# A change to a kernel

A Trainium2 kernel in Tile for eight cores. Each change is traced through the code before it is run; then its result is given, and at the end why.

## The inputs

From the reference program:

~~~python
kernel_name = 'mk_macaron_d1_jaxref_r4_628b62'
_drawn_inputs = setup_float32
def setup_float32(seed: int=0):
    np.random.seed(seed)
    _w = jnp.asarray
    def _L0_attn_setup():
        import jax, jax.numpy as jnp
        import numpy as np
        N_HEAD = 16
        EPS = 1e-05
        ROPE_BASE = 10000.0
        key = jax.random.key(0)
        ks = jax.random.split(key, 6)
        B, T, C = (2, 512, 256)
        s = 0.02
        return {'x': jax.random.normal(ks[0], (B, T, C), dtype=jnp.float32), 'wq': jax.random.normal(ks[1], (C, C), dtype=jnp.float32) * s, 'wk': jax.random.normal(ks[2], (C, C), dtype=jnp.float32) * s, 'wv': jax.random.normal(ks[3], (C, C), dtype=jnp.float32) * s, 'wproj': jax.random.normal(ks[4], (C, C), dtype=jnp.float32) * s, 'g_rms': jnp.ones((C // N_HEAD,), dtype=jnp.float32)}
    _L0_attn_in = _L0_attn_setup()
    def _L0_ffn_setup():
        import jax, jax.numpy as jnp
        import numpy as np
        D_MODEL = 256
        EXPERT_DIM = 1024
        N_EXPERTS = 8
        CAP_FACTOR = 0.5
        key = jax.random.key(0)
        ks = jax.random.split(key, 7)
        inp = {'input': jax.random.normal(ks[0], (4, 1024, D_MODEL), dtype=jnp.float32), 'w_switch': jax.random.normal(ks[1], (D_MODEL, N_EXPERTS), dtype=jnp.float32) * 0.02, 'b_switch': jnp.zeros((N_EXPERTS,), jnp.float32), 'w1': jax.random.normal(ks[2], (N_EXPERTS, D_MODEL, EXPERT_DIM), dtype=jnp.float32) * 0.02, 'b1': jnp.zeros((N_EXPERTS, EXPERT_DIM), jnp.float32), 'w2': jax.random.normal(ks[3], (N_EXPERTS, EXPERT_DIM, D_MODEL), dtype=jnp.float32) * 0.02, 'b2': jnp.zeros((N_EXPERTS, D_MODEL), jnp.float32)}
        return inp
    _L0_ffn_in = _L0_ffn_setup()
    _d = {'L0_attn_x': _L0_attn_in['x'], 'L0_attn_wq': _L0_attn_in['wq'], 'L0_attn_wk': _L0_attn_in['wk'], 'L0_attn_wv': _L0_attn_in['wv'], 'L0_attn_wproj': _L0_attn_in['wproj'], 'L0_attn_g_rms': _L0_attn_in['g_rms'], 'L0_ffn_w_switch': _L0_ffn_in['w_switch'], 'L0_ffn_b_switch': _L0_ffn_in['b_switch'], 'L0_ffn_w1': _L0_ffn_in['w1'], 'L0_ffn_b1': _L0_ffn_in['b1'], 'L0_ffn_w2': _L0_ffn_in['w2'], 'L0_ffn_b2': _L0_ffn_in['b2']}
    _x0 = _d['L0_attn_x']
    _d['L0_attn_x'] = jax.random.normal(jax.random.fold_in(jax.random.key(0), 1), (8, 1024, 256), dtype=_x0.dtype)
    del _x0
    return _d
def setup_float32(seed=0):
    import zlib
    import numpy as np
    out = dict(_drawn_inputs(seed))
    spreads = {'L0_attn_g_rms': (1.0, 0.6),
     'L0_ffn_b_switch': (0.0, 0.1),
     'L0_ffn_b1': (0.0, 0.1),
     'L0_ffn_b2': (0.0, 0.1)}
    factors = {'L0_attn_wq': 4.119, 'L0_attn_wk': 4.151, 'L0_attn_wv': 2.873}
    for name, (base, spread) in spreads.items():
        noise = np.random.default_rng([zlib.crc32(name.encode()), seed]).standard_normal(out[name].shape)
        drawn = base * np.exp(spread * noise) if base else spread * noise
        out[name] = jnp.asarray(drawn.astype(out[name].dtype))
    for name, factor in factors.items():
        out[name] = (out[name] * factor).astype(out[name].dtype)
    return out
def setup_inputs():
    return {k: jnp.asarray(v).astype(jnp.bfloat16) for k, v in setup_float32(0).items()}
~~~

## The kernel

This version passes the check below. Parts that the changes do not touch are left out, as marked.

~~~python
import numpy as np
import ml_dtypes
import concourse.tile as tile
import concourse.bass as bass
from concourse.libnrt import CoreAddress, logical_to_physical_core_id
from concourse.replica_groups import get_dma_mask_from_physical
from concourse import mybir
BF = mybir.dt.bfloat16
F32 = mybir.dt.float32
F16 = mybir.dt.float16
I32 = mybir.dt.int32
ACT = mybir.ActivationFunctionType
OP = mybir.AluOpType
AX = mybir.AxisListType
ET = mybir.EngineType
CH = 512
TOK = 1024
CAP = 512
EPS = 1e-5
SUM_MAX = 1e30
SUM_MIN = 1e-30
def input_shard_spec():
    return {"L0_attn_x": (("core_a", "core_b", "hbm"), None, None)}
# ... lines 24 to 26 left out
    def rb(a):
        u = a.astype(np.float32).view(np.uint32)
        u = ((u + 0x7FFF + ((u >> 16) & 1)) & 0xFFFF0000).astype(np.uint32)
        return u.view(np.float32)
# ... lines 31 to 37 left out
def kernel(tc, ins, outs):
# ... lines 39 to 43 left out
    tri = (p[:, None] < p[None, :]).astype(np.float32)
    blk16 = ((p[:, None] // 16) == (p[None, :] // 16)).astype(np.float32) / 16.0
    gsel = (p[:, None] == (p[None, :] % 16)).astype(np.float32)
    gswp = (p[:, None] == ((p[None, :] + 8) % 16)).astype(np.float32)
    bfc = np.concatenate([ident, tri, np.ones((128, 128), np.float32), blk16, gsel, gswp], axis=1)
    misc = np.zeros((128, 32), np.float32)
# ... lines 50 to 53 left out
    misc[:, 6:8] = -500.0 * (1.0 - misc[:, 4:6])
    misc[:, 8:16] = np.arange(8)[None, :]
    f32c = np.concatenate([ident, misc], axis=1)
    cos16, sin16 = _rope_tables()
    pidm = (np.arange(8)[None, :] < np.arange(8)[:, None]).astype(np.float32)
    t_bfc = nc.inline_tensor(bfc.astype(ml_dtypes.bfloat16), name="c_bf")
    t_f32 = nc.inline_tensor(f32c, name="c_f32")
    t_rope = nc.inline_tensor(np.tile(np.concatenate([cos16, sin16], axis=1), (8, 1)).astype(ml_dtypes.bfloat16), name="c_rope")
    t_pid = nc.inline_tensor(pidm, name="c_pid")
    from contextlib import ExitStack
    with ExitStack() as ctx:
        cp = ctx.enter_context(tc.tile_pool(name="const", bufs=1))
        wp = ctx.enter_context(tc.tile_pool(name="work", bufs=1))
        rp = ctx.enter_context(tc.tile_pool(name="rot", bufs=2))
        psum = {}
        def psum_pool(name, banks):
            if psum:
                psum["stack"].close()
            psum["stack"] = ExitStack()
            psum["pool"] = psum["stack"].enter_context(tc.tile_pool(name=name, bufs=1, space=bass.MemoryType.PSUM))
            psum["banks"] = banks
        psum_pool("psum_head", 8)
        def sbig():
            return psum["pool"].tile([128, 2, 512], F32, tag="s", bufs=2, name="s")
        def fps(dtype=F32, shape=(128, 512)):
            return psum["pool"].tile(list(shape), dtype, tag="f", bufs=psum["banks"], name="f")
        def ops():
            return psum["pool"].tile([128, 512], F32, tag="o", bufs=1, name="o")
        def xps(ex):
            return fps()[:]
        x_sb = cp.tile([128, 8, 256], BF, name="x_sb")
        cbf = cp.tile([128, 768], BF, name="cbf")
# ... lines 86 to 89 left out
        wsw = cp.tile([128, 2, 8], BF, name="wsw")
        nc.sync.dma_start(out=wsw[:], in_=ins["L0_ffn_w_switch"][:].rearrange("(k p) e -> p k e", p=128))
        cf = cp.tile([128, 160], F32, name="cf")
        nc.sync.dma_start(out=cf[:], in_=t_f32[:])
        bsw = cp.tile([128, 8], F32, name="bsw")
        nc.gpsimd.dma_start(out=bsw[:], in_=ins["L0_ffn_b_switch"][:].partition_broadcast(128))
        nc.scalar.preload_act_table_set("natural_log_exp_and_others")
        b2p = cp.tile([128, 256], BF, name="b2p")
        nc.gpsimd.memset(b2p[:], 0.0)
        nc.scalar.dma_start(out=b2p[0:8], in_=ins["L0_ffn_b2"][:, :])
        gz = cp.tile([128, 1], BF, name="gz")
        nc.gpsimd.memset(gz[:], 0.0)
        nc.scalar.dma_start(out=gz[0:16, :], in_=ins["L0_attn_g_rms"][:].rearrange("(d o) -> d o", o=1))
        fp = ctx.enter_context(tc.tile_pool(name="ffn", bufs=1))
        mid = ctx.enter_context(tc.tile_pool(name="mid", bufs=1))
        attention = ExitStack()
        ap = attention.enter_context(tc.tile_pool(name="att", bufs=1))
        qk = ap.tile([128, 2, 1024], BF, name="qk")
        kmt = ap.tile([128, 2, 2, 1024], BF, name="kmt")
        km = [kmt[:, i] for i in range(2)]
        va = ap.tile([128, 8, 16, 32], BF, name="va")
        early = ExitStack()
        ep = early.enter_context(tc.tile_pool(name="early", bufs=1))
        b1s = ep.tile([128, 1024], BF, name="b1s")
        nc.gpsimd.memset(b1s[:], 0.0)
        nc.scalar.dma_start(out=b1s[0:8], in_=ins["L0_ffn_b1"][:, :])
        w1 = cp.tile([128, 8, 2, 1024], BF, name="w1")
        w2 = cp.tile([128, 8, 8, 256], BF, name="w2")
        wnat = ep.tile([128, 4, 2, 256], BF, name="wnat")
        rope = cp.tile([128, 2048], BF, name="rope")
        for e in range(8):
            nc.sync.dma_start(out=w1[:, e], in_=ins["L0_ffn_w1"][e].rearrange("(k p) h -> p k h", p=128))
            nc.sync.dma_start(out=w2[:, e], in_=ins["L0_ffn_w2"][e].rearrange("(p m) d -> p m d", m=8))
            if e == 0:
                for i, nm in enumerate(("wq", "wk", "wv", "wproj")):
                    nc.sync.dma_start(out=wnat[:, i], in_=ins["L0_attn_" + nm][:].rearrange("(b p) c -> p b c", p=128))
                nc.sync.dma_start(out=rope[:], in_=t_rope[:])
        pid = nc.gpsimd.partition_id()
        pmask = cp.tile([1, 8], F32, name="pmask")
        nc.gpsimd.dma_start(out=pmask[:], in_=t_pid[bass.ds(pid, 1), :])
        identb, trib, onesb, blkb, gselb, gswpb = (cbf[:, i * 128:(i + 1) * 128] for i in range(6))
        identf = cf[:, 0:128]
# ... lines 132 to 135 left out
        epsc = cp.tile([128, 1], F32, name="epsc")
        nc.vector.memset(epsc[:], EPS)
        ones_w = cp.tile([128, 8], BF, name="ones_w")
        nc.vector.memset(ones_w[:], 1.0)
        onesh = cp.tile([128, 128], F16, name="onesh")
        nc.vector.memset(onesh[:], 1.0)
        onesf = cp.tile([128, 1], F32, name="onesf")
        nc.vector.memset(onesf[:], 1.0)
        ones1f = cp.tile([1, 128], F32, name="ones1f")
        nc.vector.memset(ones1f[:], 1.0)
        iotaT = cp.tile([128, CH], F16, name="iotaT")
        nc.gpsimd.iota(iotaT[:], [[1, CH]], base=0, channel_multiplier=0, allow_small_or_imprecise_dtypes=True)
        wswf = cp.tile([128, 2, 8], F32, name="wswf")
        nc.vector.tensor_copy(wswf[:], wsw[:])
# ... lines 150 to 152 left out
        csw = cp.tile([128, 8], F32, name="csw")
        nc.vector.tensor_copy(csw[:], pc[:, 0:8])
        def drain(gen):
            while True:
                try:
                    next(gen)
                except StopIteration as stop:
                    return stop.value
        def sorted_buffers(pool, pool1=None, xs0=None):
            d = dict(pool=pool)
            d["xs"] = ([xs0] if xs0 is not None else []) + [pool.tile([128, 2, 2 * CH], BF, name=f"xsc{c}") for c in range(xs0 is not None, 2)]
            d["pool1"] = pool1 = pool1 or pool
            d["perm"] = [(pool, "perm0"), (pool1, "perm1")] if xs0 is None else [(mid, "perm1"), (pool, "perm0")]
            d["ys"] = [(pool, pool1)[c].tile([128, 2, 2 * CH], BF, name=f"ysc{c}") for c in range(2)]
            d["ye"] = [pool.tile([128, 2, 2 * CH], BF, name=f"ye{i}") for i in range(2)]
            for t in d["ye"]:
                nc.gpsimd.memset(t[:], 0.0)
            for t in d["xs"][xs0 is not None:]:
                nc.vector.memset(t[:, :, CH:2 * CH], 0.0)
            return d
        buf_a = sorted_buffers(ep, mid)
        nc.gpsimd.memset(va[:], 1.0)
        xln = wp.tile([128, 8, 256], BF, name="xln")
        x1e = wp.tile([128, 8, 272], F32, name="x1")
        x2e = wp.tile([128, 8, 272], F32, name="x2")
        x1, x2 = x1e[:, :, 0:256], x2e[:, :, 0:256]
        nc.gpsimd.memset(x1e[:, :, 264:272], 0.0)
        b1c = cp.tile([128, 8, 8], F32, name="b1c")
        b2c = cp.tile([128, 2, 8], F32, name="b2c")
        wT = cp.tile([128, 3, 2, 256], BF, name="wT")
        wS = cp.tile([128, 2, 2, 256], BF, name="wS")
        wpT = cp.tile([128, 4, 272], BF, name="wpT")
        gcol = cp.tile([128, 2], F32, name="gcol")
        def bias_prep(wq):
            pb = fps(dtype=BF, shape=(128, 1024))
            for m in range(8):
                nc.tensor.transpose(pb[:, m * 128:(m + 1) * 128], b1s[:].rearrange("p (c m) -> p m c", m=8)[:, m, :], identb)
            nc.vector.tensor_copy(b1c[:], pb[:].rearrange("p (m c) -> p m c", c=128)[:, :, 0:8])
            pb = fps(dtype=BF, shape=(128, 256))
            for k in range(2):
                nc.tensor.transpose(pb[:, k * 128:(k + 1) * 128], b2p[:, k * 128:(k + 1) * 128], identb)
            nc.vector.tensor_copy(b2c[:], pb[:].rearrange("p (k c) -> p k c", c=128)[:, :, 0:8])
        def weight_prep(wq):
            for i in range(3):
                for kc in range(2):
# ... lines 198 to 201 left out
                    if i < 2:
                        v = wT[:, i, kc, :].rearrange("p (h t d) -> p h t d", t=2, d=8)
                        o = wS[:, i, kc, :].rearrange("p (h t d) -> p h t d", t=2, d=8)
                        nc.gpsimd.tensor_copy(o[:, :, 0, :], v[:, :, 1, :])
                        nc.gpsimd.tensor_copy(o[:, :, 1, :], v[:, :, 0, :])
            pg = fps()
            nc.tensor.matmul(pg[:, 0:1], lhsT=gselb, rhs=gz[:], start=True, stop=True)
# ... lines 209 to 212 left out
        wpp = ep.tile([128, 2, 4, 4, 32], BF, name="wpp")
        def spread_projection():
            nc.gpsimd.memset(wpp[:], 0.0)
            for ob in range(2):
                for a in range(2):
                    for b in range(2):
                        v = wnat[:, 3, ob, a * 128:(a + 1) * 128].rearrange("p (r b d) -> p r b d", b=2, d=16)
                        nc.gpsimd.tensor_copy(wpp[:, ob, a * 2 + b, :, 0:16], v[:, :, b, :])
        def projection_prep():
            for g in range(4):
# ... lines 223 to 236 left out
        def moments(src, nb):
            st = rp.tile([128, nb, 6], F32, tag="ln_st", name="ln_st", padded_shape=[128, 8, 6])
            mv = rp.tile([128, nb, 2], F32, tag="ln_mv", name="ln_mv", padded_shape=[128, 8, 2])
# ... lines 240 to 246 left out
            rstd = rp.tile([128, nb], F32, tag="ln_rstd", name="ln_rstd", padded_shape=[128, 8])
            lnv = rp.tile([128, nb], F32, tag="ln_lnv", name="ln_lnv", padded_shape=[128, 8])
            nc.scalar.activation(lnv[:], mv[:, :, 1], ACT.Ln, bias=epsc[:, 0:1])
            nc.scalar.activation(rstd[:], lnv[:], ACT.Exp, scale=-0.5)
            yield
            return mv, rstd
        def normal(src, nb, mv, rstd, out_bf, ex):
            if ex:
                nmr = rp.tile([128, nb], F32, tag="ln_nmr", name="ln_nmr", padded_shape=[128, 8])
                nc.vector.scalar_tensor_tensor(nmr[:], mv[:, :, 0], -1.0, rstd[:], op0=OP.mult, op1=OP.mult)
            for b in range(nb):
                if ex:
                    nc.scalar.activation(out_bf[:, b, :], src[:, b, :], ACT.Identity, bias=nmr[:, b:b + 1], scale=rstd[:, b:b + 1])
                else:
                    nc.vector.tensor_scalar(
                        out_bf[:, b, :], src[:, b, :], mv[:, b, 0:1], rstd[:, b:b + 1], op0=OP.subtract, op1=OP.mult)
            yield
        def products(src, c, exact_bf16, ex):
            dt = BF if exact_bf16 else F32
            pl = psum["pool"].tile([128, 32], F32, tag="f", bufs=psum["banks"], name="pl", padded_shape=[128, 512])
            w = wsw if exact_bf16 else wswf
            for h in range(0, 4, 2):
                xT = fp.tile([128, 512], dt, tag="xT", name="xT", bufs=2, padded_shape=[128, 1024 if exact_bf16 else 512])
                pt = fps(dtype=dt, shape=(128, 512))
                ptv = pt[:].rearrange("p (b k t) -> p b k t", b=2, k=2)
                for b in range(2):
                    for k in range(2):
                        nc.tensor.transpose(ptv[:, b, k, :], src[:, 4 * c + h + b, k * 128:(k + 1) * 128],
                                            identb if exact_bf16 else identf)
                (nc.scalar.copy if ex else nc.vector.tensor_copy)(xT[:], pt[:])
                yield
                for b in range(2):
# ... lines 279 to 281 left out
            yield
            return pl
        def logits(src, c, products_of, L, ex):
            nb, b0 = 4, 4 * c
            src, xl = src[:, b0:b0 + nb, :], xln[:, b0:b0 + nb, :]
            mv, rstd = yield from moments(src, nb)
            S = [128, nb, 8]
            def t8(nm, dtype=F32):
                return rp.tile(S, dtype, name=nm, bufs=2)
            l1 = t8("r_l1")
            nc.vector.tensor_tensor(l1[:], csw[:].unsqueeze(1).to_broadcast(S), mv[:, :, 0:1].to_broadcast(S), op=OP.mult)
            l2 = t8("r_l2")
            products_of(l2[:], l1[:])
            l3 = t8("r_l3")
            nc.vector.tensor_tensor(l3[:], l2[:], rstd[:].unsqueeze(2).to_broadcast(S), op=OP.mult)
            nc.vector.tensor_tensor(L[:, b0:b0 + nb, :], l3[:], bsw[:].unsqueeze(1).to_broadcast(S), op=OP.add)
            yield
            yield from normal(src, nb, mv, rstd, xl, ex)
        def less(pl):
            return lambda to, l1: nc.vector.tensor_tensor(to, pl[:].rearrange("p (b e) -> p b e", e=8), l1, op=OP.subtract)
        def both(src, c, exact_bf16, L, ex):
            pl = yield from products(src, c, exact_bf16, ex)
            yield from logits(src, c, less(pl), L, ex)
        hi, lo = xln[:, 0:4], xln[:, 4:8]
        def split(c):
            nc.gpsimd.tensor_copy(hi, x1[:, 4 * c:4 * c + 4, :])
            nc.gpsimd.tensor_tensor(lo, x1[:, 4 * c:4 * c + 4, :], hi, op=OP.subtract)
            yield
        def raw_products(c):
            xT = []
            for t in (hi, lo):
# ... lines 313 to 319 left out
                xT.append(fp.tile([128, 1024], BF, tag="xT", name="xT", bufs=2))
# ... lines 321 to 334 left out
        def second_logits(c, ex):
            t = x2e[:, 4 * c:4 * c + 4]
            def products_of(to, l1):
                nc.vector.tensor_tensor(to, t[:, :, 264:272], l1, op=OP.subtract)
                nc.vector.tensor_tensor(to, t[:, :, 256:264], to, op=OP.add)
            yield from logits(x2, c, products_of, Lb, ex)
        def routing(tag):
            return dict(oh=wp.tile([128, 8, 8], BF, name="oh" + tag), slot=wp.tile([128, 8], F32, name="slot" + tag),
                        off=wp.tile([128, 2, 2, 8], F32, name="off" + tag), ti=wp.tile([1, 32], I32, name="ti" + tag),
                        tot=wp.tile([128, 8], F32, name="tot" + tag))
        def route(r, L, c):
            S = [128, 4, 8]
            L, oh, slot, off, ti = L[:, 4 * c:4 * c + 4, :], r["oh"][:, 4 * c:4 * c + 4, :], r["slot"][:, 4 * c:4 * c + 4], r["off"], r["ti"]
            def t8(nm, dtype=F32, shape=S):
                return rp.tile(shape, dtype, name=nm, bufs=2)
# ... lines 350 to 353 left out
            cand = t8("r_cand")
            nc.vector.scalar_tensor_tensor(cand[:], lt[:], 64.0, iota8.unsqueeze(1).to_broadcast(S), op0=OP.mult, op1=OP.add)
            best = t8("r_best", shape=[128, 4])
            nc.vector.tensor_reduce(best[:], cand[:], axis=AX.X, op=OP.min)
# ... lines 358 to 372 left out
            s2 = t8("r_s2")
            nc.vector.tensor_tensor(s2[:], prv, oh, op=OP.mult)
            nc.vector.tensor_reduce(slot, s2[:], axis=AX.X, op=OP.add)
            nc.vector.tensor_copy(off[:, c], pr[:, 32:48].rearrange("p (i e) -> p i e", e=8))
            nc.vector.tensor_copy(ti[:, 8 + 8 * c:16 + 8 * c], off[0:1, c, 0, :])
            if c == 0:
                nc.vector.tensor_copy(ti[:, 24:32], off[0:1, 0, 1, :])
            else:
                nc.vector.tensor_tensor(r["tot"][:], off[:, 0, 1, :], off[:, 1, 1, :], op=OP.add)
                nc.vector.tensor_scalar(ti[:, 0:8], r["tot"][0:1, :], 1.0, float(CH), op0=OP.max, op1=OP.min)
            yield
        why = "counts of tokens, clamped to the chunk by the routing"
        def w1t(e, k, m):
            return w1[:, e, k, :].rearrange("p (c m) -> p m c", m=8)[:, m, :]
        def load_regs(ap, engines, lo, hi):
            return nc.values_load_multi_w_load_instructions(ap, engines=engines, min_val=lo, max_val=hi,
                                                            skip_runtime_bounds_check_because=why)[1]
        def counts(r):
            ti = r["ti"]
            wid = load_regs(ti[0:1, 0:8], (ET.DVE, ET.PE, ET.Activation), 1, CH)
            offs = [load_regs(ti[0:1, 8 + 8 * c:16 + 8 * c], (ET.DVE, ET.Pool), 0, CH) for c in range(2)]
            w0 = load_regs(ti[0:1, 24:32], (ET.DVE, ET.Pool), 0, CH)
            r["regs"] = wid, offs, w0
        def slot_diagonals(r, d, c):
            if c == 0:
                r["dg"] = d["pool"].tile([128, 8, 128], F16, name="dg", bufs=1)
            for b in range(4 * c, 4 * c + 4):
                nc.gpsimd.tensor_scalar(r["dg"][:, b, :], identf, r["slot"][:, b:b + 1], None, op0=OP.mult)
        def sort(r, d, c, ex):
            pool, tag = d["perm"][c]
            perm = pool.tile([128, 4, CH], BF, tag=tag, name="perm", bufs=1)
            for b in range(4):
                nc.vector.tensor_scalar(perm[:, b, :], iotaT[:], r["slot"][:, 4 * c + b:4 * c + b + 1], None, op0=OP.is_equal)
                if b % 2:
                    yield
            for k in range(2):
                ps = fps()
                for b in range(4):
                    nc.tensor.matmul(ps[:], lhsT=xln[:, 4 * c + b, k * 128:(k + 1) * 128], rhs=perm[:, b, :],
                                     start=(b == 0), stop=(b == 3))
                (nc.scalar.copy if k and ex else nc.vector.tensor_copy)(d["xs"][c][:, k, 0:CH], ps[:])
                yield
        def experts(r, d):
# ... lines 416 to 419 left out
            def set_shapes(e):
                s_pe, s_v, s_a = nc.tensor.shape_register(e), nc.vector.shape_register(e), nc.scalar.shape_register(e)
                nc.tensor.move_shape([s_pe], [[(1, wid[e])]])
                nc.vector.move_shape([s_v], [[(1, wid[e])]])
                if ex:
                    nc.scalar.move_shape([s_a], [[(1, wid[e])]])
                sh.append((s_pe, s_v, s_a))
            xes, hTs = {}, {}
            def gather(e):
                xe = xes[e] = pool.tile([128, 2, 2 * CH], BF, tag="xe", name="xe", bufs=2)
                nc.vector.tensor_copy(xe[:, :, 0:CH], xs[0][:, :, bass.ds(offs[0][e], CH)])
                nc.vector.tensor_copy(xe[:, :, bass.ds(w0[e], CH)], xs[1][:, :, bass.ds(offs[1][e], CH)])
            def stage1(e):
# ... lines 433 to 435 left out
                hT = hTs[e] = fp.tile([128, 8, CH], BF, tag="hT", name="hT", bufs=2)
                for m in range(8):
                    ph = xps(ex)
                    for k in range(2):
                        nc.tensor.matmul(ph[:, 0:CH].shape_from_register(s_pe), lhsT=w1t(e, k, m),
                                         rhs=xe[:, k, 0:CH].shape_from_register(s_pe), start=(k == 0), stop=(k == 1))
                    if ex and m != 6:
                        nc.scalar.activation(hT[:, m, :].shape_from_register(s_a), ph[:, 0:CH].shape_from_register(s_a),
                                             ACT.Relu, bias=b1c[:, m, e:e + 1])
                    else:
                        nc.vector.tensor_scalar(hT[:, m, :].shape_from_register(s_v), ph[:, 0:CH].shape_from_register(s_v),
                                                b1c[:, m, e:e + 1], 0.0, op0=OP.add, op1=OP.max)
                    if m % 4 == 3:
                        yield
            def stage2(e):
# ... lines 451 to 453 left out
                for dblk in range(2):
                    py = xps(ex)
                    for m in range(8):
                        nc.tensor.matmul(py[:, 0:CH].shape_from_register(s_pe),
                                         lhsT=w2[:, e, m, dblk * 128:(dblk + 1) * 128],
                                         rhs=hT[:, m, :].shape_from_register(s_pe), start=(m == 0), stop=(m == 7))
                    if ex and dblk == 0 and e % 2:
                        nc.scalar.activation(ye[:, dblk, 0:CH].shape_from_register(s_a), py[:, 0:CH].shape_from_register(s_a),
                                             ACT.Identity, bias=b2c[:, dblk, e:e + 1])
                    else:
                        nc.vector.tensor_scalar(ye[:, dblk, 0:CH].shape_from_register(s_v), py[:, 0:CH].shape_from_register(s_v),
                                                b2c[:, dblk, e:e + 1], None, op0=OP.add)
                    if dblk == 0:
                        yield
                (nc.gpsimd if e < 6 else nc.vector).tensor_copy(yo[0][:, :, bass.ds(offs[0][e], CH)], ye[:, :, 0:CH])
                nc.gpsimd.tensor_copy(yo[1][:, :, bass.ds(offs[1][e], CH)], ye[:, :, bass.ds(w0[e], CH)])
                yield
            gather(0)
            yield
            for e in range(9):
                if e < 7:
                    gather(e + 1)
                a = stage1(e) if e < 8 else iter(())
                b = stage2(e - 1) if e else iter(())
                next(a, None)
                next(b, None)
                yield
                next(a, None)
                next(b, None)
                yield
        def unsort_prep(r, d):
# ... lines 485 to 487 left out
            for c in range(2):
                psl = fps()
                nc.tensor.matmul(psl[:], lhsT=onesh[:], rhs=dg[:, 4 * c:4 * c + 4, :].rearrange("p b t -> p (b t)"), start=True, stop=True)
                srow = pool.tile([128, CH], F16, name="srow", bufs=1)
                nc.scalar.copy(srow[:], psl[:])
                yield
                permT = d["perm"][c][0].tile([128, 4, CH], BF, tag=d["perm"][c][1], name="permT", bufs=1)
                r["permT"].append(permT)
                for j in range(4):
                    nc.vector.tensor_scalar(permT[:, j, :], srow[:], pcol[j], None, op0=OP.is_equal)
                yield
        def unsort(r, d, c, emit, act):
            permT, yc, pool = r["permT"][c], d["ys"][c], d["pool"]
            ys = (pool, d["pool1"])[c].tile([128, 4, 256], BF, name="yst", tag=f"yst{c}", bufs=1)
            for h in range(0, 4, 2):
                pt = fps(dtype=BF, shape=(128, 2, 256))
                for j in range(2):
                    for k in range(2):
                        nc.tensor.transpose(pt[:, j, k * 128:(k + 1) * 128], yc[:, k, (h + j) * 128:(h + j + 1) * 128], identb)
                (nc.scalar.copy if act and h else nc.vector.tensor_copy)(ys[:, h:h + 2, :], pt[:])
            yield
            for b in range(4):
# ... lines 510 to 516 left out
        def send_counts(r, tag):
            every = wp.tile([1, 8, 8], F32, name="every" + tag)
            with tc.collective(replica_groups=[list(range(8))], shared_outs=[every[:]], sems=1) as cc:
                (recv,) = cc.sems
                cc.remote_dma_broadcast_einops(every[:], r["tot"][0:1, :], remote_sem=recv, repeat="R p f -> S p R f")
                yield
                cc.wait_inc(recv, 16, acquire=[every[:]])
            yield every
        def keep_half(r, every, tag):
            em = rp.tile([1, 8, 8], F32, name="em", bufs=1)
            nc.vector.tensor_tensor(em[:], every[:], pmask[:].unsqueeze(2).to_broadcast([1, 8, 8]), op=OP.mult)
            b0 = rp.tile([1, 8], F32, name="b0", bufs=1)
            nc.vector.tensor_reduce(b0[:], em[:].rearrange("p r e -> p e r"), axis=AX.X, op=OP.add)
            pb = fps()
            nc.tensor.matmul(pb[:, 0:8], lhsT=ones1f[:], rhs=b0[:], start=True, stop=True)
            base = rp.tile([128, 8], F32, name="base", bufs=1)
# ... lines 533 to 535 left out
            b2 = rp.tile([128, 2, 8], F32, name="bb", bufs=1)
            nc.vector.tensor_tensor(b2[:], base[:].unsqueeze(1).to_broadcast([128, 2, 8]), off[:, :, 0, :], op=OP.subtract)
            nc.vector.tensor_tensor(b2[:, 1, :], b2[:, 1, :], off[:, 0, 1, :], op=OP.add)
            k2 = rp.tile([128, 2, 4, 8], F32, name="k2", bufs=1)
            nc.vector.tensor_tensor(k2[:], r["oh"][:].rearrange("p (c b) e -> p c b e", c=2),
                                    b2[:].unsqueeze(2).to_broadcast([128, 2, 4, 8]), op=OP.mult)
            pos = rp.tile([128, 8], F32, name="pos", bufs=1)
            nc.vector.tensor_reduce(pos[:], k2[:].rearrange("p c b e -> p (c b) e"), axis=AX.X, op=OP.add)
            nc.vector.tensor_tensor(pos[:], pos[:], r["slot"][:], op=OP.add)
            hk = r["hk"] = wp.tile([128, 8], F32, name="hk" + tag)
            nc.vector.tensor_scalar(hk[:], pos[:], float(CAP), 0.5, op0=OP.is_lt, op1=OP.mult)
            yield
        bias_prep(ep)
        La = wp.tile([128, 8, 8], F32, name="La")
        ra = routing("a")
        pls = [drain(products(x_sb, c, True, True)) for c in range(2)]
        for c in range(2):
            drain(logits(x_sb, c, less(pls[c]), La, True))
            drain(route(ra, La, c))
        later = []
        phase = [0]
        busy = [0]
        def together(mains, *fills):
            fills = list(fills)
            left = len(fills)
            with tc.manual_schedule(engines={ET.PE, ET.DVE, ET.Activation, ET.Pool}):
                for main in mains:
                    phase[0] += 1
                    main, need = main if isinstance(main, tuple) else (main, 0)
                    while fills and left - len(fills) < need:
                        drain(fills.pop(0))
                    for _ in main:
                        if later:
                            later.pop(0)()
                        while fills:
                            try:
# ... lines 572 to 576 left out
                phase[0] += 1
                while later:
                    later.pop(0)()
                for f in fills:
                    drain(f)
        def delay(n):
            for _ in range(n):
                yield
# ... lines 585 to 591 left out
        def fill(r, d, tag, to, src, *more):
            sent = send_counts(r, tag)
            next(sent)
            yield from unsort_prep(r, d)
            for m in more:
                yield from m
            every = next(sent)
            drain(sent)
            yield
            yield from keep_half(r, every, tag)
            yield from skip_half(r, tag, to, src)
        def skip_half(r, tag, to, src):
            hd = wp.tile([128, 8], F32, name="hd" + tag)
            nc.vector.tensor_scalar(hd[:], r["hk"][:], -1.0, 0.5, op0=OP.mult, op1=OP.add)
            for g in range(8):
                nc.vector.scalar_tensor_tensor(to[:, g, :], xln[:, g, :], hd[:, g:g + 1], src[:, g, :], op0=OP.mult, op1=OP.add)
                if g % 2:
                    yield
        def emit1(g, py):
            nc.vector.scalar_tensor_tensor(x1[:, g, :], py, ra["hk"][:, g:g + 1], x1[:, g, :], op0=OP.mult, op1=OP.add)
        together([experts(ra, buf_a)], delay(1), fill(ra, buf_a, "a", x1, x_sb, projection_prep()))
        def inputs(hf, ex, xa, xaT):
            src = x1[:, 4 * hf:4 * hf + 4, :]
            mv, rstd = yield from moments(src, 4)
            if ex:
                yield from normal(src[:, 0:2], 2, mv[:, 0:2], rstd[:, 0:2], xa[:, 0:2], False)
                yield from normal(src[:, 2:4], 2, mv[:, 2:4], rstd[:, 2:4], xa[:, 2:4], True)
            else:
                yield from normal(src, 4, mv, rstd, xa, False)
            for k in range(2):
                pt = fps(dtype=BF)
                for b in range(4):
                    nc.tensor.transpose(pt[:, b * 128:(b + 1) * 128], xa[:, b, k * 128:(k + 1) * 128], identb)
                (nc.scalar.copy if ex and k else nc.vector.tensor_copy)(xaT[:, k, :], pt[:, 0:512])
                yield
        def heads(hf, i, a, xaT, temps, ex=False):
# ... lines 628 to 636 left out
            nc.scalar.activation(sq, p0[:, 0:512], ACT.Square)
            nc.vector.tensor_tensor(t1, p0[:, 0:512], rope[:, hf * 512:hf * 512 + 512], op=OP.mult)
            nc.vector.tensor_tensor(t2, p1[:, 0:512], rope[:, 1024 + hf * 512:1024 + hf * 512 + 512], op=OP.mult)
            yield 1
            pm = fps()[:]
            nc.tensor.matmul(pm[:, 0:512], lhsT=blkb, rhs=sq, start=True, stop=True)
            nc.scalar.activation(lnm, pm[:, 0:512], ACT.Ln, bias=epsc[:, 0:1])
            if ex and i:
                rrs = [rr, sq]
                for b in range(2):
                    nc.scalar.activation(rrs[b], lnm, ACT.Exp, scale=-0.5, bias=off_mask[b])
            else:
                nc.scalar.activation(rr, lnm, ACT.Exp, scale=-0.5)
            nc.vector.tensor_tensor(t1, t1, t2, op=OP.add)
            yield 1
            if i == 0:
                nc.vector.tensor_tensor(qk[:, a, hs], t1, rr, op=OP.mult)
            elif ex:
                for b in range(2):
                    nc.vector.tensor_tensor(km[b][:, a, hs], t1, rrs[b], op=OP.mult)
            else:
                for b in range(2):
                    nc.vector.scalar_tensor_tensor(km[b][:, a, hs], t1, par[b], rr, op0=OP.mult, op1=OP.mult)
            yield
        def values_of(hf, xaT):
            for kb in range(4):
                pv = fps()
                for kc in range(2):
                    nc.tensor.matmul(pv[:, 0:256], lhsT=xaT[:, kc, kb * 128:(kb + 1) * 128], rhs=wT[:, 2, kc, :],
                                     start=(kc == 0), stop=(kc == 1))
                nc.vector.tensor_copy(va[:, 4 * hf + kb, :, 0:16], pv[:, 0:256].rearrange("p (h d) -> p h d", d=16))
                if kb % 2:
                    yield 1
        def first_temps():
            g = fp.tile([128, 8, CH], BF, tag="hT", name="hT", bufs=2)
            ln = fp.tile([128, 512], F32, tag="xT", name="lnm", bufs=2)
            return g[:, 0], g[:, 1], g[:, 2], g[:, 3], ln[:]
        def temps():
            def t(nm, bufs=1):
                return ar.tile([128, 512], BF, name=nm, bufs=bufs)[:]
            return t("sq"), t("t1", 2), t("t2"), t("rr"), ar.tile([128, 512], F32, name="lnm", tag="dn")[:]
        first = x2e[:].rearrange("p b d -> p (b d)").bitcast(BF)[:, 0:4 * CH].rearrange("p (a c) -> p a c", c=CH)
        xa0, xaT0 = first[:, 0:2].rearrange("p a (b d) -> p (a b) d", d=256), first[:, 2:4]
        def qkv_second():
            xa = ar.tile([128, 4, 256], BF, name="xa")
            xaT = ar.tile([128, 2, 512], BF, name="xaT")
            yield from inputs(1, False, xa, xaT)
            for i in (1, 0):
                for a in range(2):
                    yield from heads(1, i, a, xaT, temps)
            yield from values_of(1, xaT)
        shuf = [16 + (i % 16) for i in range(32)]
        def attend(q0, nq, kbs, finish):
            per = 512 // nq
            units = [(g, s) for g in range(4) for s in range(0, len(kbs), per)]
            Ps, po = {}, {}
            def scores(u, rp2):
                g, s0 = u
                a, b = g // 2, g % 2
                if rp2 == 0:
                    Ps[u] = ar.tile([128, 4, 512], BF, name="P", tag="P", bufs=3)
                P = Ps[u]
                s = sbig()
                for j in range(2):
                    r = rp2 * 2 + j
                    sl = slice(32 * r, 32 * r + 32)
                    for i in range(per):
                        kb = kbs[s0 + i]
                        nc.tensor.matmul(s[:, j, i * nq:(i + 1) * nq], lhsT=km[b][sl, a, kb * 128:(kb + 1) * 128],
                                         rhs=qk[sl, a, q0:q0 + nq], start=True, stop=True, tile_position=(32 * r, 0))
                nc.scalar.activation(P[:, 2 * rp2:2 * rp2 + 2, :], s[:], ACT.Exp, scale=0.25)
            def values(u):
                g, s0 = u
                a, b = g // 2, g % 2
                if s0 == 0:
                    po[g] = ops()
                P = Ps.pop(u)
                for i in range(per):
                    kb = kbs[s0 + i]
                    for r in range(4):
                        h = 8 * a + 2 * r + b
                        nc.tensor.matmul(po[g][32 * r:32 * r + 32, 0:nq], lhsT=va[:, kb, h, :], rhs=P[:, r, i * nq:(i + 1) * nq],
                                         start=(s0 + i == 0), stop=(s0 + i == len(kbs) - 1), tile_position=(0, 32 * r))
                if s0 + per >= len(kbs):
                    finish(g, po.pop(g))
            for i, u in enumerate(units):
                scores(u, 0)
                yield
                scores(u, 1)
                if i:
                    values(units[i - 1])
                yield
            values(units[-1])
        def store_partial(g, po):
            nc.vector.tensor_copy(osum[:, g, :], po[:])
        yTs = {}
        def normalise(q0, nq, partial):
            def f(g, po):
                if g == 0:
                    yTs[q0] = fp.tile([128, 8, CH], BF, tag="hT", name="yT", bufs=2)
                yT = yTs[q0]
                osb = ar.tile([128, 512], F32, name="osb", tag="osb", bufs=2)
                if partial:
                    nc.vector.tensor_tensor(osb[:, 0:nq], po[:, 0:nq], osum[:, g, 0:nq], op=OP.add)
                else:
                    nc.vector.tensor_copy(osb[:, 0:nq], po[:, 0:nq])
                dn = ar.tile([128, 512], F32, name="dn", tag="dn")
                at = g + 4 * (q0 // 512)
                def extremes():
                    nc.vector.tensor_reduce(sums[:, 0, at:at + 1], dn[:, 0:nq], axis=AX.X, op=OP.max)
                    nc.vector.tensor_reduce(sums[:, 1, at:at + 1], dn[:, 0:nq], axis=AX.X, op=OP.min)
                if g == 3 and not partial:
                    ln = fp.tile([128, 512], F32, tag="xT", name="lns", bufs=2)
                    halves = [slice(i, i + 256) for i in range(0, nq, 256)]
                    for h in halves:
                        nc.vector.stream_shuffle(dn[:, h], osb[:, h], shuf)
                        nc.scalar.activation(ln[:, h], dn[:, h], ACT.Ln)
                        nc.scalar.activation(ln[:, h], ln[:, h], ACT.Exp, scale=-1.0)
                    extremes()
                    for h in halves:
                        nc.vector.tensor_tensor(yT[:, g, h], osb[:, h], ln[:, h], op=OP.mult)
                    return
                later.append(lambda: nc.vector.stream_shuffle(dn[:, 0:nq], osb[:, 0:nq], shuf))
                later.append(extremes)
                for i in range(0, nq, 128):
                    later.append(lambda i=i: nc.vector.reciprocal(dn[:, i:i + 128], dn[:, i:i + 128]))
                later.append(lambda: nc.vector.tensor_tensor(yT[:, g, 0:nq], osb[:, 0:nq], dn[:, 0:nq], op=OP.mult))
            return f
        def project(q0, nq, after):
            while phase[0] <= after or later:
                yield
            yT = yTs[q0]
            for tb in range(nq // 128):
                blk = q0 // 128 + tb
                pr = fps()
                for g in range(4):
                    nc.tensor.matmul(pr[:, 0:272], lhsT=yT[:, g, tb * 128:(tb + 1) * 128], rhs=wpT[:, g, :],
                                     start=(g == 0), stop=(g == 3))
                nc.vector.tensor_tensor(x2e[:, blk, :], pr[:, 0:272], x1e[:, blk, :], op=OP.add)
                yield 1
        drain(unsort(ra, buf_a, 0, emit1, True))
        drain(inputs(0, True, xa0, xaT0))
        for i in (1, 0):
            drain(heads(0, i, 0, xaT0, first_temps, True))
        early.close()
        ar = attention.enter_context(tc.tile_pool(name="attr", bufs=1))
        osum = fp.tile([128, 8, CH], BF, tag="hT", name="osum", bufs=2)
        sums = ar.tile([128, 2, 8], F32, name="sums")
        psum_pool("psum_att", 3)
        start = phase[0]
        Lb = wp.tile([128, 8, 8], F32, name="Lb")
        rb = routing("b")
        xs0 = buf_a["ys"][1]
        def early_sort(ex):
            yield from second_logits(0, ex)
            yield from route(rb, Lb, 0)
            nc.gpsimd.memset(xs0[:, :, CH:2 * CH], 0.0)
            yield from sort(rb, dict(xs=[xs0], perm=[(mid, "perm1")]), 0, ex)
        together([attend(0, 512, [0, 1, 2, 3], store_partial), (attend(0, 512, [4, 5, 6, 7], normalise(0, 512, True)), 6),
                  attend(512, 512, list(range(8)), normalise(512, 512, False))],
                 values_of(0, xaT0), heads(0, 1, 1, xaT0, temps), heads(0, 0, 1, xaT0, temps), unsort(ra, buf_a, 1, emit1, False), split(0), qkv_second(), raw_products(0), project(0, 512, start + 2), raw_products(1), early_sort(False))
        psum_pool("psum_tail", 8)
        drain(project(512, 512, 0))
        def with_maximum():
            yT = fp.tile([128, 8, CH], BF, tag="hT", name="yT", bufs=2)
            kv = fp.tile([128, 8, CH], BF, tag="hT", name="kv", bufs=2)
            ks = kv[:, 0:2].rearrange("p x c -> p (x c)")
            vs = kv[:, 4:6].rearrange("p x (y d) -> p (x y) d", d=128)
            qs = yT[:, 4, 0:128]
            with tc.For_i(0, 8) as blk:
                with tc.For_i(0, 2) as a, tc.For_i(0, 2) as b:
# ... lines 808 to 812 left out
                    for r in range(4):
                        sl = slice(32 * r, 32 * r + 32)
                        s2 = [fps(), fps()]
                        m = rp.tile([128, 3], F32, name="rowmax", bufs=2)
                        P = ar.tile([128, 4, 512], BF, name="P", tag="P", bufs=3)
                        PT = ar.tile([128, 4, 512], BF, name="P", tag="P", bufs=3)
# ... lines 819 to 823 left out
                        nc.vector.tensor_tensor(m[:, 2:3], m[:, 0:1], m[:, 1:2], op=OP.max)
                        nc.vector.tensor_scalar(m[:, 2:3], m[:, 2:3], -0.25, None, op0=OP.mult)
                        for i in range(2):
                            nc.scalar.activation(P[:, i, :], s2[i][:], ACT.Exp, scale=0.25, bias=m[:, 2:3])
# ... lines 828 to 834 left out
                    osb = ar.tile([128, 512], F32, name="osb", tag="osb", bufs=2)
                    dn = ar.tile([128, 512], F32, name="dn", tag="dn")
                    nc.vector.tensor_copy(osb[:, 0:128], po[:, 0:128])
                    nc.vector.stream_shuffle(dn[:, 0:128], osb[:, 0:128], shuf)
                    nc.vector.reciprocal(dn[:, 0:128], dn[:, 0:128])
                    nc.vector.tensor_tensor(yT[:].rearrange("p g t -> p (g t)")[:, bass.ds(a * 1024 + b * 512, 128)], osb[:, 0:128], dn[:, 0:128], op=OP.mult)
                pr = fps()
                for g in range(4):
                    nc.tensor.matmul(pr[:, 0:272], lhsT=yT[:, g, 0:128], rhs=wpT[:, g, :], start=(g == 0), stop=(g == 3))
                at = bass.ds(blk * 272, 272)
                nc.vector.tensor_tensor(x2e[:].rearrange("p b d -> p (b d)")[:, at], pr[:, 0:272], x1e[:].rearrange("p b d -> p (b d)")[:, at], op=OP.add)
        ext = rp.tile([128, 4], F32, name="ext", bufs=1)
        nc.vector.tensor_reduce(ext[:, 0:1], sums[:, 0, :], axis=AX.X, op=OP.max)
        nc.vector.tensor_reduce(ext[:, 1:2], sums[:, 1, :], axis=AX.X, op=OP.min)
        nc.vector.tensor_scalar(ext[:, 2:3], ext[:, 0:1], SUM_MAX, None, op0=OP.is_gt)
        nc.vector.scalar_tensor_tensor(ext[:, 3:4], ext[:, 1:2], SUM_MIN, ext[:, 2:3], op0=OP.is_lt, op1=OP.add)
        pe = fps()
        nc.tensor.matmul(pe[0:1, 0:1], lhsT=ext[:, 3:4], rhs=onesf[:], start=True, stop=True)
        unsafe = rp.tile([1, 1], I32, name="unsafe", bufs=1)
# ... lines 854 to 863 left out
        lp = ctx.enter_context(tc.tile_pool(name="late", bufs=1))
# ... lines 865 to 870 left out
        def emit2(g, z):
            nc.vector.scalar_tensor_tensor(x3[:, g, :], z, rb["hk"][:, g:g + 1], x2[:, g, :], op0=OP.mult, op1=OP.add)
        pid_s = nc.sync.partition_id()
        PIECE = 2
        pieces = 8 // PIECE
        allx = [x1e[:].rearrange("p b d -> p (b d)").bitcast(BF)[:, 0:4096].rearrange("p (r c) -> p r c", r=8)]
        allx += [lp.tile([128, 8, PIECE * 256], BF, name=f"allx{i}")[:] for i in range(1, pieces)]
        def assemble(cc, i):
            blocks = slice(PIECE * i, PIECE * (i + 1))
            mine = x3[:, blocks, :].rearrange("p b d -> p (b d)")
            for arm in tc.SwitchCoreId([ET.Pool], n=128):
                rank = arm.logical % 8
                first = arm.logical - rank
                def route_to(src, dst):
                    a, b = (logical_to_physical_core_id(c, arm.node_id_4) for c in (src, dst))
                    return CoreAddress.from_physical(b), get_dma_mask_from_physical(a, b)
                if rank:
                    to, mask = route_to(arm.logical, first)
                    cc.remote_dma(allx[i][:, rank, :], mine, remote_sem=cc.sems[i], pid=to.pnc, routing_id=to.rid, dma_engine_mask=mask)
                else:
                    if i == 0:
                        cc.wait_entry_barrier(synchronizes=allx)
                    n = sum(bin(route_to(first + r, first)[1]).count("1") for r in range(1, 8))
                    cc.wait_inc(cc.sems[i], n, acquire=[allx[i]])
            with tc.If(pid_s == 0):
                for r in range(8):
                    src = allx[i][:, r, :].rearrange("p (b d) -> p b d", d=256) if r else x3[:, blocks, :]
                    nc.sync.dma_start(out=out_d[r, PIECE * 128 * i:PIECE * 128 * (i + 1)].rearrange("(b p) d -> p b d", p=128), in_=src)
        together([experts(rb, buf_b)], delay(1), fill(rb, buf_b, "b", x2, x2))
        with tc.collective(replica_groups=[list(range(8))], shared_outs=allx, sems=pieces) as cc:
            for c in range(2):
                rest = unsort(rb, buf_b, c, emit2, True)
                next(rest)
                for i in range(pieces // 2):
                    for _ in range(PIECE):
                        next(rest, None)
                    assemble(cc, pieces // 2 * c + i)
                drain(rest)
        psum["stack"].close()
~~~

## The check

Each version is built for the chip and then run in the instruction-level simulator with its race detector on. The run must end, and the outputs must be finite and agree with the reference within bounds. A version can fail by a data race, a semaphore race, a deadlock, NaN or inf, wrong values, a read of memory that it has not written, or a refusal by the build. The simulator fills memory that was never written with NaN and refuses most reads of bytes that still belong to an earlier tile. Tile gives a tile its slot at its first write; tiles of one tag take their slots in the order in which the code first writes them, while other ready work may be reordered; a deadlock over slots is found when the kernel is built.

## Change 1, to the kernel above

~~~diff
--- before.py
+++ after.py
@@ -730,6 +730,7 @@
         def store_partial(g, po):
             nc.vector.tensor_copy(osum[:, g, :], po[:])
         yTs = {}
+        RECIPROCAL = 0x7EF311C7
         def normalise(q0, nq, partial):
             def f(g, po):
                 if g == 0:
@@ -741,6 +742,8 @@
                 else:
                     nc.vector.tensor_copy(osb[:, 0:nq], po[:, 0:nq])
                 dn = ar.tile([128, 512], F32, name="dn", tag="dn")
+                rz = ar.tile([128, 512], F32, name="rz")
+                rt = ar.tile([128, 512], F32, name="rt")
                 at = g + 4 * (q0 // 512)
                 def extremes():
                     nc.vector.tensor_reduce(sums[:, 0, at:at + 1], dn[:, 0:nq], axis=AX.X, op=OP.max)
@@ -758,6 +761,17 @@
                     return
                 later.append(lambda: nc.vector.stream_shuffle(dn[:, 0:nq], osb[:, 0:nq], shuf))
                 later.append(extremes)
+                if partial or g < 2:
+                    x, z, t, y = dn[:, 0:nq], rz[:, 0:nq], rt[:, 0:nq], osb[:, 0:nq]
+                    later.append(lambda: nc.gpsimd.tensor_scalar(z.bitcast(I32), x.bitcast(I32), -1.0, float(RECIPROCAL), op0=OP.mult, op1=OP.add))
+                    for i in range(3):
+                        two = 2.0 if i else -2.0
+                        later.append(lambda: nc.gpsimd.tensor_tensor(t, x, z, op=OP.mult))
+                        later.append(lambda two=two: nc.gpsimd.tensor_scalar(t, t, two, None, op0=OP.add))
+                        later.append(lambda: nc.gpsimd.tensor_tensor(z, t, z, op=OP.mult))
+                    later.append(lambda: nc.gpsimd.tensor_scalar(z, z, -1.0, None, op0=OP.mult))
+                    later.append(lambda: nc.gpsimd.tensor_tensor(yT[:, g, 0:nq], y, z, op=OP.mult))
+                    return
                 for i in range(0, nq, 128):
                     later.append(lambda i=i: nc.vector.reciprocal(dn[:, i:i + 128], dn[:, i:i + 128]))
                 later.append(lambda: nc.vector.tensor_tensor(yT[:, g, 0:nq], osb[:, 0:nq], dn[:, 0:nq], op=OP.mult))
~~~

### Trace

1. The diff, in order.
 - A Python constant `RECIPROCAL = 0x7EF311C7`.
 - Two tiles `rz` and `rt`, [128, 512] F32, from `ar` (bufs=1), requested on each call of `f`.
 - When `partial or g < 2`: after the shuffle and `extremes`, twelve Pool closures go into `later` and `f` returns. The four DVE reciprocals and the DVE multiply are skipped for those groups.
 - Unchanged: `dn` has tag "dn" with one slot, `osb` has two slots, and the `g == 3 and not partial` branch issues its DVE work inline.

2. Arithmetic. The seed is R minus the bits of x, with R = 2129859015. The Trainium skill says integer operands are converted to fp32 on the ordinary elementwise path, so bits near 2^30 round to about 64 to 128 units. Against a 2^23 mantissa that is about 1e-5, harmless for a seed. Trip 0: t = xz − 2, so z becomes −z1. Trip 1: t = 2 − x·z1, z = −z2. Trip 2: z = −z3. The last scalar multiply by −1 gives +z3. The sign closes, and a seed error of about 5 percent squared three times is far below bf16 resolution.

3. Closures. `x, z, t, y` are locals of one call of `f` and are not rebound after creation. `two=two` is bound as a default. `yT` and `g` belong to the call. No late-binding fault.

4. Engine legality. The Pool operands `dn`, `rz`, `rt`, `osb` and `yT` are all SBUF tiles; no PSUM operand reaches Pool. `x` is written by the queued `stream_shuffle` and `z` by the seed, each before its first read. `rz` and `rt` go unwritten for groups 2 and 3 of the non-partial pass, but nothing reads them there.

5. Queue length. Per changed group: shuffle 1, extremes 1, seed 1, Newton 9, negate 1, multiply 1 = 14 items. Before the change it was 2 + 4 + 1 = 7. `together` removes one per main step: `if later: later.pop(0)()`. Lines 572 to 576 are left out; they stand inside the fill loop after the printed pop.

6. Second main, `attend(0, 512, [4, 5, 6, 7], ...)`. per = 512 // 512 = 1, so 16 units and 32 steps. `finish` runs inside `values(units[i - 1])` at i = 4, 8, 12, which are steps 10, 18, 26, and group 3 runs after step 32.
 - Step 10: 14 queued. Steps 10 to 17 remove 8, leaving 6.
 - Step 18: 20. After 8 pops, 12.
 - Step 26: 26. Steps 26 to 32 remove 7, leaving 19.
 - End: group 3 adds 14, leaving 33.

7. Does `osb` (two slots) lock at group 3 here? 23 items are gone, so group 1's last five (items 24 to 28) are not yet issued, and the last of them reads the `osb` slot group 3 wants. Those five are all Pool work whose inputs are already issued. DVE stalls at group 3's add while Pool runs them. Between them, fills could interpose Pool work, but `project` stops at `while phase[0] <= after or later` once it is the head fill. `raw_products` is partly left out, so its Pool work cannot be fully judged. On the printed lines this is a stall, not a cycle.

8. Third main, `attend(512, 512, list(range(8)), ...)`: 32 units, 64 steps. `finish` runs at i = 8, 16, 24, i.e. steps 18, 34, 50, and group 3 after step 64.
 - Steps 1 to 17: 33 − 17 = 16. Step 18 adds 14: 30.
 - Steps 18 to 33: 30 − 16 = 14. Step 34 adds 14: 28.
 - Steps 34 to 49: 28 − 16 = 12. Step 50 adds group 2's old-style 7: 19.
 - Steps 50 to 64: 19 − 15 = 4.
 At step 18, 40 items are gone and `osb` of the earlier group 2 is still owed items 41 and 42, again Pool work only: another stall that resolves.

9. What are the four left over? Group 2's seven are shuffle, extremes, four `nc.vector.reciprocal(dn[:, i:i + 128], ...)` and the final DVE multiply. Fifteen pops remove the 12 older ones plus shuffle, extremes and the first reciprocal. Three reciprocals and the multiply remain, all on DVE and all using group 2's `dn`.

10. Group 3 of that main then runs `f(3, po)` at once. Its branch does `nc.vector.stream_shuffle(dn[:, h], osb[:, h], shuf)` inline, the first write of a new tile of tag "dn". That tag has one slot, held by group 2's `dn`. The slot is released only after all accessors of group 2's `dn`, including the three reciprocals and the multiply. Those are emitted afterwards by `while later: later.pop(0)()`, on DVE too. `with tc.manual_schedule(engines={ET.PE, ET.DVE, ...})` lists DVE, so DVE keeps the written order: the shuffle stands in front of the instructions it waits for.

11. Does the passing version escape this, as it must? With 7 items per group: second main, 8 pops between groups and 7 before group 3 empty the queue, and group 3 leaves 7. In the third main those go in steps 1 to 7. Group 2's seven, pushed at step 50, are gone by step 56, before group 3. The queue is empty at the inline branch, so the count agrees with a passing kernel. The backlog from 14-item groups is what breaks it.

12. Other places. `project(0, ...)` now never sees an empty `later` during the third main, so it and the fills behind it run in the final `drain(f)`, after the queue is emptied. That costs time only. `yTs[512]` takes `osum`'s slot, whose last read is in the second main; its first write comes later. The added space is 2 × 2 KiB per partition; the pool total cannot be formed from the printed lines.

13. Weighing. The `osb` waits resolve through Pool. The `dn` wait is a DVE instruction waiting for later DVE instructions in a fixed order, independent of data and timing. The build's slot search should find it before any value is computed. The forecast is a deadlock on the single "dn" slot at group 3 of the third attend, with residual doubt about the left-out fill loop and the space total.

Verdict before the run: it deadlocks (chance of passing: 8 in 100).

### Result

The version deadlocked.

~~~text
concourse.bass_interp.DeadlockException: Deadlock detected!
Tile dn_2554 (needed by I-2558, InstStreamShuffle from kernel.py::755) is waiting for a slot of tag 'dn' (without tag= or offset=, a tile's tag is its name) of pool 'attr' (bufs=1); all of that tag's slots are held by dn_2437.
Tile f_2590 (needed by I-2591, InstMatmult from kernel.py::787) is waiting for a slot of tag 'f' (without tag= or offset=, a tile's tag is its name) of pool 'psum_att' (bufs=3); all of that tag's slots are held by f_2572, f_2578, f_2584.
If the tiles on a line above must be live at the same time, raise bufs= for their tag or give some of them another tag.
Core 0, ins I-2559, InstActivation from kernel.py::756 deadlocked waiting for instruction I-2558, InstStreamShuffle from kernel.py::755 to complete in instruction I-2559
Core 0, ins I-2560, InstActivation from kernel.py::757 deadlocked waiting for instruction I-2559, InstActivation from kernel.py::756 to complete in instruction I-2560
Core 0, ins I-2561, InstStreamShuffle from kernel.py::755 deadlocked waiting for instruction I-2558, InstStreamShuffle from kernel.py::755 to start in instruction I-2561
Core 0, ins I-2562, InstActivation from kernel.py::756 deadlocked waiting for instruction I-2561, InstStreamShuffle from kernel.py::755 to complete in instruction I-2562
Core 0, ins I-2562, InstActivation from kernel.py::756 deadlocked waiting for instruction I-2560, InstActivation from kernel.py::757 to start in instruction I-2562
Core 0, ins I-2563, InstActivation from kernel.py::757 deadlocked waiting for instruction I-2562, InstActivation from kernel.py::756 to complete in instruction I-2563
Core 0, ins I-2564, InstTensorReduce from kernel.py::749 deadlocked waiting for instruction I-2561, InstStreamShuffle from kernel.py::755 to complete in instruction I-2564
Core 0, ins I-2564, InstTensorReduce from kernel.py::749 deadlocked waiting for instruction I-2558, InstStreamShuffle from kernel.py::755 to complete in instruction I-2564
[cut]
~~~

## Trying a fix

Steps 9 and 10 found this fault. dn_2554 is the third attend's group 3 tile, I-2558 its inline shuffle at line 755, and dn_2437 group 2's tile, whose queued DVE readers come later. The f_2590 line is likely only a consequence. The queue must be emptied before that shuffle.

~~~diff
--- before.py
+++ after.py
@@ -750,4 +750,6 @@
                     nc.vector.tensor_reduce(sums[:, 1, at:at + 1], dn[:, 0:nq], axis=AX.X, op=OP.min)
                 if g == 3 and not partial:
+                    while later:
+                        later.pop(0)()
                     ln = fp.tile([128, 512], F32, tag="xT", name="lns", bufs=2)
                     halves = [slice(i, i + 256) for i in range(0, nq, 256)]
~~~

The loop writes group 2's three reciprocals and its multiply in front of the shuffle on DVE. All their inputs are already written, so the single dn slot comes free. The queue holds four items there, and no tile or space is added. Earlier osb stalls wait on Pool alone, and the message names none of them. The remaining risks are bounds, space and the order of left-out fills, which now run in the final drain. They weigh modestly. Chance of passing: 84 in 100.

The patched version passed the check.

The run confirms that emptying the queue before group 3's inline shuffle removes the cycle, and that space, values and the final drain stay within the check; the patched version was not run on a chip. The patch cures the fault and keeps the whole Pool reciprocal. It gives up only the deferral of group 2's last four DVE operations past that point. A second slot for tag "dn" is another place, not run.

## Why change 1 failed

The rule comes from the code's order and `bufs=1`: a first write of a one-slot tag must stand behind every use of the tile that holds the slot when both are on an engine whose order `manual_schedule` fixes. Nothing in `f` enforced that before the change. The passing kernel was protected only by its count of 7 items per group, which empties `later` before group 3's inline branch.

On a chip. The build stops while the instructions are being ordered, so no program exists and nothing reaches a chip.

The trace in hindsight. Steps 9 and 10 decided it, and they hold. The recount gives 14 items per changed group, 33 after the second attend, then 30, 28, 19 and 4 at the named points: 87 of 91 closures gone before group 3.

The patched version shows that the `osb` stalls of steps 7 and 8 resolve, since it leaves them in place and passes. Steps 5, 7 and 12 leaned on the left-out part of `together`; one pop per step fits both runs. The arithmetic of step 2 now has a passing comparison behind it. Step 12's "costs time only" is borne out as to correctness; time was not measured.

To carry over. When a change adds closures to a queue drained one per step, recount what is left at each point that first writes a tile inline while all slots of its tag may be held; leftovers that still use the old tile and come later on the same fixed-order engine close a cycle. Leftovers on another engine only delay the write, unless they in turn wait for something behind it.
